# Four-direction selective scan, window attention and mixture of experts block

A Trainium2 kernel in Tile, and a series of changes to it. Each change is traced through the code, then its result is given.

For each of four images the kernel applies group norm, selective scans in four directions, a layer norm with GELU and a residual, attention, and a routed mixture of experts. Each stage is a Python generator; `Machine` keeps an estimated clock per engine and picks which pending instruction is issued next, while `Stock` hands out SBUF and PSUM tiles and takes them back after their last issued use. The vector engine runs the scans, the scalar engine computes the decays `dA`, and `fold_y` sums the 16 states of each channel with 32-row matmuls. `ydr` holds the running scan output of an image, split into two halves of 512 positions; `normal` seeds it, each `fold_y` adds one direction in the order 1, 3, 0, 2, and `tile` reads it. The hardware waits are derived from the tile accesses in the order of issue.

## The inputs

The reference program's inputs, by name, type and shape:

~~~text
x: float32 [4, 384, 32, 32]
L0_conv_x_proj_weight: float32 [4, 44, 384]
L0_conv_dt_projs_weight: float32 [4, 384, 12]
L0_conv_dt_projs_bias: float32 [4, 384]
L0_conv_A_logs: float32 [1536, 16]
L0_conv_Ds: float32 [1536]
L0_conv_ln_weight: float32 [384]
L0_conv_ln_bias: float32 [384]
L1_attn_qkv_w: float32 [384, 1152]
L1_attn_qkv_b: float32 [1152]
L1_attn_proj_w: float32 [384, 384]
L1_attn_proj_b: float32 [384]
L1_attn_gate: float32 [384]
L1_ffn_gate_w: float32 [384, 4]
L1_ffn_gate_b: float32 [4]
L1_ffn_w1: float32 [4, 384, 1536]
L1_ffn_b1: float32 [4, 1536]
L1_ffn_w2: float32 [4, 1536, 384]
L1_ffn_b2: float32 [4, 384]
~~~

## The kernel

This version passes the check below. Parts that the changes do not touch are left out, as marked.

~~~python
from contextlib import ExitStack
import numpy as np
import concourse.bass as bass
import concourse.tile as tile
from concourse import mybir
from concourse.bass import ts
from concourse.masks import make_identity
from concourse._compat import with_exitstack
F32 = mybir.dt.float32
AF = mybir.ActivationFunctionType
ALU = mybir.AluOpType
AX = mybir.AxisListType
PSUM = bass.MemoryType.PSUM
P = 128
B, D, HH, WW = 4, 384, 32, 32
L = HH * WW
T = D // P
HB = 512
NH = L // HB
KG, NS, R = 4, 16, 12
XR = R + 2 * NS
GROUPS = 32
GC = D // GROUPS
HEADS, HD, WIN = 6, 64, 64
JB = P // 32
NB = T * JB
SG = 4
NG = NS // SG
LH = L // 2
KW = WIN + P
NE, HID = 4, 4 * D
CH = 384
NCH, HT = HID // CH, CH // P
MB = 2 * L // P + NE - 1
NT = L // P
NROW, NHS, NWT = 10, 4, 8
EARLY, LATER = -6.0, 6.0
LEAD = 0.6
HID_RANK = 2
GELU_BIAS = EARLY
FAVOUR = 1.0
TILES, EPS = 3, 1e-5
CORES = 1
NEG = -1.0e30
def bcast(ap, n):
    return ap.unsqueeze(1).to_broadcast([ap.shape[0], n, ap.shape[1]])
def bcast_last(ap, n):
    return ap.unsqueeze(2).to_broadcast([ap.shape[0], ap.shape[1], n])
def flat(ap):
    return ap.rearrange("p a b -> p (a b)")
def colmajor(ap):
    return ap.rearrange("p (h w) -> p w h", w=WW)
class Stock:
    def __init__(self, m, pool, tag, n, shape):
        self.m, self.free = m, []
        self.tags, self.queue = {}, []
        self.add(pool, tag, n, shape)
    def add(self, pool, tag, n, shape):
        self.free += [(pool, f"{tag}{i}", shape, 0.0) for i in range(n)]
    def now(self, name):
        pool, tag, shape, t = self.free.pop(0)
        ap = pool.tile(shape, F32, tag=tag, name=name)
        self.tags[id(ap)] = pool, tag, shape, ap
        self.m.written[ap.tensor.name] = t, None
        return ap
    def take(self, name, rank=1, n=1):
        me = [n, rank]
        self.queue.append(me)
        self.queue.sort(key=lambda q: q[1])
        yield lambda: len(self.free) >= n and (n > 1 or self.first() is me)
        self.queue.remove(me)
        got = [self.now(name) for _ in range(n)]
        return got if n > 1 else got[0]
    def first(self):
        return next(me for me in self.queue if me[0] == 1)
    def give(self, *tiles):
        for ap in tiles:
            pool, tag, shape, ap = self.tags.pop(id(ap))
            name = ap.tensor.name
            t = max(self.m.written.pop(name)[0], self.m.read.pop(name, (0.0, None))[0])
            self.free.append((pool, tag, shape, t))
class Op:
    def __init__(self, eng, outs, ins, cost, table, size):
        self.eng, self.outs, self.ins, self.cost, self.table, self.size = eng, outs, ins, cost, table, size
        self.work = 0.0
        self.steady = False
TABLES = {AF.Exp: "exp", AF.Ln: "ln", AF.Gelu: "gelu", AF.Sqrt: "sqrt"}
TABLE_LOAD = 1.3
class Calls(list):
    def __getattr__(self, op):
        return lambda *a, **k: self.append((op, a, k))
class Engine:
    def __init__(self, m, name, real):
        self.m, self.name, self.real = m, name, real
    def __getattr__(self, op):
        return lambda *a, **k: self.run(op, a, k)
    def run(self, op, a, k):
        yield self.ask(op, a, k)
        return getattr(self.real, op)(*a, **k)
    def all(self, calls):
        asked = [self.ask(*c) for c in calls]
        outs, ins = ([ap for o in asked for ap in getattr(o, side)] for side in ("outs", "ins"))
        whole = Op(self.name, outs, ins, sum(o.cost for o in asked), None, 0)
        whole.work = sum(o.work for o in asked)
        whole.steady = asked[-1].steady
        yield whole
        for op, a, k in calls:
            getattr(self.real, op)(*a, **k)
    def ask(self, op, a, k):
        aps = [v for v in list(a) + [v for n, v in k.items() if n not in ("out", "accum_out")] if hasattr(v, "tensor")]
        if "out" in k:
            outs, ins = [k["out"]], aps
        else:
            outs, ins = aps[:1], aps[1:]
        if op == "value_load":
            outs, ins = [], aps
        if op == "tensor_tensor_reduce":
            outs, ins = outs + ins[-1:], ins[:-1]
        if k.get("accum_out") is not None:
            outs = outs + [k["accum_out"]]
        for v in list(k.values()):
            if isinstance(v, bass.IndirectOffsetOnAxis):
                ins = ins + [v.ap]
        n = max(v.free_size() if callable(v.free_size) else v.free_size for v in (outs if op == "matmul" else outs + ins))
        size, table = 0, None
        if "dma" in op:
            size = max(_nbytes(v) for v in outs + ins[:1])
            if op == "indirect_dma_start":
                size = P * D * 4
            cost = dict(pool=1.0, act=0.38, sp=0.48)[self.name]
        elif self.name == "pe":
            cost = max(n, 90) * (0.00088 if op == "transpose" else 0.00176)
            if outs[0].shape[0] == 32:
                cost = 0.108 + 0.000417 * n
            if ins[0].shape[0] < 32:
                cost *= 0.6
        elif self.name == "act":
            cost = 0.08 + 0.00085 * n + 0.1 * sum(hasattr(k.get(v), "tensor") for v in ("bias", "scale"))
            cost += 0.19 if "accum_out" in k else 0.0
            table = TABLES.get(a[2]) if op == "activation" else None
        elif self.name == "pool":
            cost = 0.1 + 0.0022 * n
        elif self.name == "sp":
            cost = 1.5
        else:
            cost = 0.17 + 0.00198 * n if "scan" in op else 0.14 + 0.00105 * n
            if n < 256 and not any(v.space == PSUM for v in outs + ins):
                cost += 0.5
        asked = Op(self.name, outs, ins, cost, table, size)
        if self.name == "pe":
            asked.steady = outs[0].shape[0] == 32
            asked.work = cost * min(ins[0].shape[0], P) / P if outs[0].shape[0] > 32 else 0.5 * cost
        return asked
def _nbytes(ap):
    n = 4
    for s in ap.shape:
        n *= s
    return n
HOP = 0.15
DMA_RATE, DMA_TIME = 0.38e6, 2.2
class Machine:
    def __init__(self, nc):
        self.clock = dict(pe=0.0, act=0.0, dve=0.0, pool=0.0, sp=0.0)
        self.busy = dict(self.clock)
        self.written, self.read = {}, {}
        self.dram, self.worked = {}, {}
        self.dma, self.table, self.t, self.reach = 0.0, None, 0.0, 0.0
        self.pending = {e: [] for e in self.clock}
        self.waiting = []
        self.pe, self.act, self.dve = Engine(self, "pe", nc.tensor), Engine(self, "act", nc.scalar), Engine(self, "dve", nc.vector)
        self.pool, self.sp = Engine(self, "pool", nc.gpsimd), Engine(self, "sp", nc.sync)
    def span(self, ap):
        lo = ap.offset
        if not isinstance(lo, int):
            return 0, 1 << 60
        return lo, lo + sum(s * (n - 1) for s, n in ap.ap) + 1
    def ready(self, op):
        t = 0.0
        for ap in op.ins:
            t = max(t, self.when(ap, op.eng, False))
        for ap in op.outs:
            t = max(t, self.when(ap, op.eng, True))
        return t
    def margin(self, op, bias):
        return MARGIN if bias and op.eng in QUEUES else 0.0
    def when(self, ap, eng, write):
        name = ap.tensor.name
        if name in self.dram:
            lo, hi = self.span(ap)
            return max([t for l, h, t, w in self.dram[name] if l < hi and lo < h and (w or write)], default=0.0)
        t, e = self.written.get(name, (0.0, None))
        t += HOP if e != eng else 0.0
        if write:
            r, e = self.read.get(name, (0.0, None))
            t = max(t, r + (HOP if e != eng else 0.0))
        return t
    def settled(self, *tiles):
        names = [ap.tensor.name for ap in tiles]
        return lambda: max(self.written.get(n, (0.0, None))[0] for n in names) <= self.t + SOON
    def account(self, op, start):
        e = op.eng
        if op.table and op.table != self.table:
            start += TABLE_LOAD
            self.table = op.table
        end = start + op.cost
        if e == "pe":
            left, end = op.cost, start
            while left > 0:
                n = int(end / WINDOW)
                f = 1.0 if op.steady or self.worked.get(n - 1, 0.0) > WINDOW / 3 else COLD
                step = min(left * f, (n + 1) * WINDOW - end + 1e-6)
                self.worked[n] = self.worked.get(n, 0.0) + op.work * step / f / op.cost
                left, end = left - step / f, end + step
        self.busy[e] += end - max(self.clock[e], start)
        self.clock[e] = end
        if op.size:
            self.dma = max(self.dma, end) + op.size / DMA_RATE
            end = max(end + DMA_TIME, self.dma + 1.0)
            e = "dma"
        for aps, log, w in ((op.ins, self.read, False), (op.outs, self.written, True)):
            for ap in aps:
                name = ap.tensor.name
                if str(ap.space) .endswith(bass.MemoryType.DRAM):
                    self.dram.setdefault(name, []).append((*self.span(ap), end, w))
                elif log.get(name, (0.0, None))[0] <= end:
                    log[name] = end, e
        self.reach = max(self.reach, end)
    def spawn(self, gen, bias=0.0, done=None):
        self.step(gen, bias, done)
    def step(self, gen, bias, done):
        while True:
            try:
                r = next(gen)
            except StopIteration:
                if done:
                    done()
                return
            if isinstance(r, Op):
                self.pending[r.eng].append([max(self.ready(r) + self.margin(r, bias), self.t), bias, r, gen, done])
                return
# ... lines 241 to 243 left out
    def together(self, gens, most, bias=0.0):
        gens, state = list(gens), dict(active=0)
        def ended():
            state["active"] -= 1
        while gens or state["active"]:
            while gens and state["active"] < most:
                state["active"] += 1
                self.spawn(gens.pop(0), bias, ended)
            yield lambda: state["active"] < (most if gens else 1)
    def choose(self, eng):
        c, now = self.pending[eng], self.clock[eng]
        t0 = max(now, min(p[0] for p in c))
        able = [p for p in c if p[0] <= t0 + 0.05]
        if eng == "act":
            same = [p for p in able if p[2].table in (None, self.table)]
            late = [p for p in able if p[2].table not in (None, self.table) and t0 - p[0] > PATIENCE]
            able = late or same or able
        best = min(able, key=lambda p: p[0] + p[1])
        return t0, best
    def run(self):
        while True:
# ... lines 265 to 278 left out
            if best is None:
                if not self.waiting or self.t > self.reach:
                    break
                self.t += 0.5
# ... lines 283 to 294 left out
PATIENCE = 3.0
SOON = 0.5
WINDOW, COLD = 3.413, 1.9
MARGIN, QUEUES = 1.0, ("sp",)
# ... lines 299 to 306 left out
):
    nc = tc.nc
    const = ctx.enter_context(tc.tile_pool(name="const", bufs=1))
    dram = ctx.enter_context(tc.tile_pool(name="dram", bufs=2, space=bass.MemoryType.DRAM))
    def const_load(src, shape, name):
        dst = const.tile(shape, F32, name=name)
        nc.sync.dma_start(dst, src)
        return dst
# ... lines 315 to 321 left out
    ag_sb = const_load(ag, [P, T], "ag_sb")
    vb_sb = const_load(vb.rearrange("(t p) -> p t", p=P), [P, T], "vb_sb")
    gw_sb = const_load(gw, [P, T, NE], "gw_sb")
    gb_sb = const_load(gb.partition_broadcast(P), [P, NE], "gb_sb")
    b2_sb = const_load(b2, [NE, D], "b2_sb")
    ident = const.tile([P, P], F32, name="ident")
    make_identity(nc, ident)
    eps = const.tile([P, 1], F32, name="eps")
    nc.vector.memset(eps, 1e-5)
    half = const.tile([P, 1], F32, name="half")
    nc.vector.memset(half, -0.5)
    dsum = const.tile([P, T], F32, name="dsum")
    nc.vector.tensor_reduce(dsum, ds_sb.rearrange("p k t -> p t k"), AX.X, ALU.add)
    fold = const.tile([P, 32], F32, name="fold")
    nc.vector.tensor_reduce(fold, ident.rearrange("p (d s) -> p d s", s=SG), AX.X, ALU.add)
    gm = const.tile([P, T, GROUPS], F32, name="gm")
    nc.gpsimd.memset(gm, 1.0 / GC)
    nc.gpsimd.affine_select(
        gm, gm, pattern=[[P, T], [-GC, GROUPS]], compare_op=ALU.is_ge, fill=0.0,
        base=0, channel_multiplier=1,
# ... lines 342 to 346 left out
    gt_sb = const.tile([GROUPS, D], F32, name="gt_sb")
# ... lines 348 to 356 left out
    mask = const.tile([P, KW], F32, name="mask")
# ... lines 358 to 366 left out
    ones = const.tile([P, P], F32, name="ones")
    nc.vector.memset(ones, 1.0)
    before = const.tile([P, P], F32, name="before")
    nc.gpsimd.memset(before, 1.0)
# ... lines 371 to 374 left out
    count = const.tile([P, MB], F32, name="count")
    count_p = const.tile([P, NT], F32, name="count_p")
    a4 = const.tile([P, KG, T, JB, NG], F32, name="a4")
    m = Machine(nc)
    ps_a = ctx.enter_context(tc.tile_pool(name="ps_a", bufs=1, space=PSUM))
    ps_b = ctx.enter_context(tc.tile_pool(name="ps_b", bufs=1, space=PSUM))
# ... lines 381 to 383 left out
    with tc.tile_pool(name="setup", bufs=1) as setup:
        count_i = setup.tile([P, MB], mybir.dt.int32, name="count_i")
        nc.gpsimd.iota(count_i, pattern=[[1, MB]], base=0, channel_multiplier=0)
        nc.vector.tensor_copy(count, count_i)
        nc.vector.tensor_scalar(count_p, count[:, :NT], float(P), None, ALU.mult)
        al_sb = setup.tile([P, KG, T, NS], F32, name="al_sb")
        nc.sync.dma_start(al_sb, alog)
        sel = setup.tile([P, JB, P], F32, name="sel_j")
# ... lines 392 to 397 left out
        own = setup.tile([P, SG], F32, name="own")
        nc.vector.tensor_reduce(own, ident.rearrange("p (d s) -> p s d", s=SG), AX.X, ALU.add)
        for j in range(JB):
            ps = banks.now("ps_al")
            pv = ps[:, : KG * T * NS]
            nc.tensor.matmul(
                pv, sel[:, j, :], al_sb.rearrange("p k t n -> p (k t n)"), start=True, stop=True
            )
            am = setup.tile([P, KG * T * NG, SG], F32, tag="am", name="am")
            nc.vector.tensor_tensor(
                am, pv.rearrange("p (f s) -> p f s", s=SG), bcast(own, KG * T * NG), ALU.mult
            )
            nc.vector.tensor_reduce(
                a4[:, :, :, j, :], am.rearrange("p (k t g) s -> p k t g s", k=KG, t=T), AX.X, ALU.add
            )
            banks.give(ps)
        nc.scalar.activation(a4, a4, AF.Exp)
        nc.vector.tensor_scalar(a4, a4, -1.0, None, ALU.mult)
    work = ctx.enter_context(tc.tile_pool(name="work", bufs=1))
    rp = ctx.enter_context(tc.tile_pool(name="rp", bufs=2))
    zs_ = Stock(m, work, "z", 7, [P, L])
    dtus, dts = (Stock(m, work, n, 4, [P, L]) for n in ("dtu", "dts"))
    bs_, cs_ = (Stock(m, work, n, 4, [P, L]) for n in ("rb", "rc"))
    rows = Stock(m, work, "row", NROW, [P, D])
    xbs, xbts, hss, ybs = (
        Stock(m, work, tag, n, [P, D]) for tag, n in (("xb", 1), ("xbt", 2), ("hs", NHS), ("yb", 1))
    )
    srows = Stock(m, work, "sr", 4 * CORES, [P, D])
    us_all = Stock(m, work, "u", 2, [P, L])
    keys = Stock(m, work, "key", 2, [P, T * KW])
    yps = Stock(m, work, "yp", 2, [P, LH])
    pts_ = Stock(m, work, "pt", 3, [P, 4 * P])
    wts = Stock(m, work, "wt", NWT, [P, T * CH])
    sts = Stock(m, rp, "st", 4, [P, 6 * NH])
    rns = Stock(m, rp, "rn", 6, [P, 4])
    bbs_ = Stock(m, rp, "bb", 3, [P, HID // P])
    udr = [dram.tile([T, P, L], F32, tag="udr", name="udr") for _ in range(B)]
    xdr = [dram.tile([KG, XR, L], F32, tag="xdr", name="xdr") for _ in range(B)]
    ydr = [dram.tile([T, JB, P // 2, LH], F32, tag="ydr", name="ydr") for _ in range(B)]
    t2dr = [dram.tile([P, T, L], F32, tag="t2dr", name="t2dr") for _ in range(B)]
    tkdr = [dram.tile([NT, P, D], F32, tag="tkdr", name="tkdr") for _ in range(B)]
    xsdr = [dram.tile([MB * P, D], F32, name="xsdr", tag=f"xs{n}", bufs=1) for n in range(2)]
    ysdr = [dram.tile([MB * P, D], F32, tag="ysdr", name="ysdr") for _ in range(B)]
    wl1 = dram.tile([NE, NCH, P, T * CH], F32, name="wl1", bufs=1)
    wl2 = dram.tile([NE, NCH, P, HT * D], F32, name="wl2", bufs=1)
    pwl = dram.tile([P, T * D], F32, name="pwl", bufs=1)
    ORDER = (1, 3, 0, 2)
    turns = [(b, ORDER[ki]) for b in range(B) for ki in range(KG)]
    blocks = [(i, t, j) for i in range(len(turns)) for t in range(T) for j in range(JB)]
    NSLOT = len(blocks) * NG
    SP = 2 * NG
    TS, IS = JB * NG, NB * NG
    AHEAD = 3
    xds, dtws, bcs, dtrs, spreads = {}, {}, {}, {}, {}
    zs, das, ready = {}, {}, set()
    have = set()
    count_of = dict(scan=0, times=0)
    pe, act, dve, pool, sp = m.pe, m.act, m.dve, m.pool, m.sp
    def place_of(s):
        return s // SP * 2 + s % 2, s % SP // 2
    def scans(n):
        return lambda: count_of["scan"] >= n
    def copy(dst, src):
        if on_vector():
            yield from dve.tensor_copy(dst, src)
        else:
            yield from act.copy(dst, src)
    def on_vector():
        lead = FAVOUR if count_of["scan"] < NSLOT else 0.1
        return m.clock["dve"] + lead < m.clock["act"]
    def prepare():
        yield scans(2)
        w = yield from wts.take("pw_sb")
        wv = w.rearrange("p (t o) -> p t o", t=T)
        yield from sp.dma_start(wv, pw.rearrange("(t p) o -> p t o", p=P))
        yield from pool.tensor_tensor(wv, wv, bcast_last(ag_sb, D), ALU.mult)
        yield from sp.dma_start(pwl, w)
        ps = yield from banks.take("ps_pb")
        mm = Calls()
        for o in range(T):
            for t in range(T):
# ... lines 479 to 481 left out
                )
        yield from pe.all(mm)
        yield from dve.tensor_tensor(pb_sb, ps[:, :T], pb_sb, ALU.add)
        banks.give(ps)
        wts.give(w)
        zero = yield from rows.take("zero")
        yield from pool.memset(zero, 0.0)
        n = 2
        for xs in xsdr:
# ... lines 491 to 508 left out
    def group_norm(b):
        yield scans(max(b * KG * IS - 80, 0))
        us_ = us_all if b else zs_
        mv = rp.tile([P, T, 2], F32, tag="mv", name="mv", bufs=1)
        def moments(t):
            u = yield from us_.take("xn")
            yield from sp.dma_start(u, x[b, ts(t, P)].rearrange("p h w -> p (h w)"))
            st = yield from sts.take("st")
            for h in range(NH):
                yield from dve.bn_stats(st[:, 6 * h : 6 * h + 6], u[:, ts(h, HB)])
            yield from dve.bn_aggr(mv[:, t, :], st)
            us_.give(u)
            sts.give(st)
        yield from m.together([moments(t) for t in range(T)], T if b == 0 else 1, EARLY)
        g = rp.tile([P, 5, T], F32, tag="g", name="g", bufs=1)
        mean, g_mean, dev, g_rstd, g_off = (g[:, n, :] for n in range(5))
        yield from dve.tensor_copy(mean, mv[:, :, 0])
        gs = rp.tile([GROUPS, 2], F32, tag="gs", name="gs")
        ps = yield from banks.take("ps_gm", 0)
        for n, src in enumerate((mean, dev)):
# ... lines 529 to 534 left out
            for o in range(T):
                yield from pe.matmul(
                    ps[:, o : o + 1], gt_sb[:, ts(o, P)], gs[:, n : n + 1], start=True, stop=True
                )
            if src is mean:
                yield from dve.tensor_copy(g_mean, ps[:, :T])
                yield from dve.tensor_tensor(dev, mean, g_mean, ALU.subtract)
                yield from dve.tensor_tensor(dev, dev, dev, ALU.mult)
                yield from dve.tensor_tensor(dev, dev, mv[:, :, 1], ALU.add)
        yield from dve.tensor_scalar(g_rstd, ps[:, :T], EPS, None, ALU.add)
        banks.give(ps)
        yield from pool.tensor_tensor(g_rstd, g_rstd, half.to_broadcast([P, T]), ALU.pow)
        yield from dve.scalar_tensor_tensor(g_off, g_mean, -1.0, g_rstd, ALU.mult, ALU.mult)
        def normal(t):
            u = yield from us_.take("un")
            yield from sp.dma_start(u, x[b, ts(t, P)].rearrange("p h w -> p (h w)"))
            yield from act.activation(
                u, u, AF.Identity, bias=g_off[:, t : t + 1], scale=g_rstd[:, t : t + 1]
            )
            yield from sp.dma_start(udr[b][t], u)
            yd = yield from zs_.take("yd")
            yield from act.activation(yd, u, AF.Copy, scale=dsum[:, t : t + 1])
            us_.give(u)
            for j in range(JB):
                yield from sp.dma_start(
                    ydr[b][t, j].rearrange("(q d) l -> d q l", q=2),
                    yd[32 * j : 32 * j + 32, :].rearrange("d (q l) -> d q l", q=2),
                )
            zs_.give(yd)
        yield from m.together([normal(t) for t in range(T)], T if b == 0 else 1, EARLY)
        have.add(("u", b))
        def project(pair):
            xos = yield from zs_.take("xo", n=2)
            for h in range(NH):
# ... lines 569 to 573 left out
                pv = ps[: 2 * XR, :]
                mm = Calls()
                for t in range(T):
                    mm.matmul(
                        pv, xw_sb[:, t, 2 * pair : 2 * pair + 2, :].rearrange("p k r -> p (k r)"),
                        uv[t], start=t == 0, stop=t == T - 1,
                    )
                yield from pe.all(mm)
                us_.give(*us)
                yield from act.copy(xos[0][: 2 * XR, ts(h, HB)], pv)
                yield from copy(
                    xos[1][: 2 * XR, :].rearrange("r (w h) -> r h w", h=HH)[:, ts(h, HH // NH), :],
                    pv.rearrange("r (h w) -> r h w", w=WW),
                )
                banks.give(ps)
# ... lines 589 to 593 left out
    def turn_loads():
        for i, (b, k) in enumerate(turns):
            yield lambda: ("x", b, k) in have and (i == 0 or (i - 1, T - 1) in dtrs)
            xd = work.tile([32 + R, HB], F32, tag="xd", name="xd")
            dtw_sb = work.tile([32 + R, D], F32, tag="dtw", name="dtw_sb")
            for h in range(NH):
                r = slice(32 * h, 32 * h + R)
                yield from sp.dma_start(xd[r], xdr[b][k, :R, ts(h, HB)])
                yield from sp.dma_start(dtw_sb[r], dtw[:, k])
            xds[i], dtws[i] = xd, dtw_sb
    def state_rows(c):
        for i, (b, k) in enumerate(turns):
            for g in range(NG):
                yield lambda: ("x", b, k) in have
                bc = yield from (cs_ if c else bs_).take("bc")
                r = R + c * NS + SG * g
                yield from sp.dma_start(
                    bc, xdr[b][k, r : r + SG, :].unsqueeze(0).to_broadcast([32, SG, L])
                )
                bcs[i, g, c] = bc
    def time_steps():
        for i, (b, k) in enumerate(turns):
            for t in range(T):
# ... lines 617 to 619 left out
                e = work.tile([P, L], F32, tag="e", name="e")
                dt = work.tile([P, L], F32, tag="dt", name="dt")
# ... lines 622 to 661 left out
                dtr = dram.tile([2, P, L], F32, tag="dtr", name="dtr", bufs=4)
# ... lines 663 to 665 left out
    def spread(c):
        for n, (i, t, j) in enumerate(blocks):
            yield lambda: (i, t) in dtrs
            dst = yield from (dtus if c else dts).take("dts")
            yield from sp.dma_start(
                dst, dtrs[i, t][c, 32 * j : 32 * j + 32, :].unsqueeze(1).to_broadcast([32, SG, L])
            )
            spreads[n, c] = dst
# ... lines 674 to 688 left out
    def decay():
        for s in range(NSLOT):
            n, g = place_of(s)
            i, t, j = blocks[n]
            yield lambda: (n, 0) in spreads
            da = yield from das_.take("dA")
            yield from act.activation(
                da, spreads[n, 0], AF.Exp, scale=a4[:, turns[i][1], t, j, g : g + 1]
            )
            das[s] = da
            if g == NG - 1:
                dts.give(spreads.pop((n, 0)))
    def times_c(s, h, on_pool):
        n, g = place_of(s)
        i = blocks[n][0]
        yield lambda: (i, g, 1) in bcs
        if on_pool:
            yield from pool.tensor_tensor(zs[s], zs[s], bcs[i, g, 1], ALU.mult)
        else:
            yield from dve.tensor_tensor(zs[s], h, bcs[i, g, 1], ALU.mult)
            das_.give(h)
        if n % NB == NB - 1:
            cs_.give(bcs.pop((i, g, 1)))
        ready.add(s)
    def scan():
        for s in range(NSLOT):
# ... lines 715 to 717 left out
            z, da = zs[s], das.pop(s)
            on_pool = count_of["times"] >= min(s + AHEAD, NSLOT) and m.clock["pool"] < m.clock["dve"] + LEAD
            h = z if on_pool else da
            if turns[i][1] >= 2:
                yield from dve.tensor_tensor_scan(
                    h[:, ::-1], da[:, ::-1], z[:, ::-1], 0.0, ALU.mult, ALU.add
                )
            else:
                yield from dve.tensor_tensor_scan(h, da, z, 0.0, ALU.mult, ALU.add)
            count_of["scan"] = s + 1
            if s % SP == 0:
                m.spawn(fold_y(n), EARLY)
            if on_pool:
                das_.give(da)
                m.spawn(times_c(s, h, True))
            else:
                yield from times_c(s, h, False)
        ended.append(True)
        yield lambda: len(das_.free) == 2
        for stock in (banks, ybank):
            stock.free.append(das_.free.pop(0))
    ended = []
    def fold_y(n):
        i, t, j = blocks[n]
        b, k = turns[i]
        rows_y = ydr[b][t, j : j + 2].rearrange("j r l -> (j r) l")
        prev = yield from yps.take("yp")
        yield from sp.dma_start(prev, rows_y)
        ps = None
        for g in range(NG):
            s = n // 2 * SP + 2 * g
            yield lambda: s in ready and s + 1 in ready
            pair = zs[s], zs[s + 1]
            yield m.settled(*pair)
            mm = Calls()
            if ps is None:
                ps = yield from banks.take("ps_y", 0)
                mm.matmul(ps, ident, prev, start=True, stop=False)
            for n_z, z in enumerate(pair):
                for h in range(2):
                    if k % 2:
                        rhs = z.rearrange("p (w h) -> p h w", h=HH)[:, ts(h, HH // 2), :]
                    else:
                        rhs = z[:, ts(h, LH)]
                    q = 32 * (2 * n_z + h)
                    mm.matmul(ps[q : q + 32, :], fold, rhs, start=False, stop=g == NG - 1)
            yield from pe.all(mm)
            zs_.give(zs.pop(s), zs.pop(s + 1))
        yield from act.copy(prev, ps)
        banks.give(ps)
        yield from sp.dma_start(rows_y, prev)
        yps.give(prev)
        folded[b] = folded.get(b, 0) + 2
        if folded[b] == KG * NB:
            have.add(("scan", b))
    folded = {}
    def three(name, src):
        yield m.settled(src)
        ps = yield from banks.take(name)
        mm = Calls()
        for t in range(T):
            mm.transpose(ps[:, ts(t, P)], src[:, ts(t, P)], ident)
        yield from pe.all(mm)
        return ps
    def norm(ps):
        rn = yield from rns.take("rn")
        st = ps[:, D : D + 6]
        mm = Calls()
        mm.bn_stats(st, ps[:, :D])
        mv = ps[:, D + 6 : D + 8]
        mm.bn_aggr(mv, st)
        mm.tensor_scalar(rn[:, 2:3], mv[:, :1], -1.0, None, ALU.mult)
        mm.tensor_scalar(rn[:, 3:], mv[:, 1:], EPS, None, ALU.add)
        yield from dve.all(mm)
        mm = Calls()
        mm.tensor_tensor(rn[:, :1], rn[:, 3:], half, ALU.pow)
        mm.tensor_tensor(rn[:, 1:2], rn[:, 2:3], rn[:, :1], ALU.mult)
        yield from pool.all(mm)
        return rn
    def normal_of(dst, ps):
        rn = yield from norm(ps)
        yield from act.activation(dst[:, :D], ps[:, :D], AF.Identity, bias=rn[:, 1:2], scale=rn[:, :1])
        banks.give(ps)
        rns.give(rn)
    def tokens(b):
        kts, vts, core, scored = {}, {}, [], set()
        scale = 1.0 / float(np.sqrt(HD))
        p = rp.tile([P, NT, NE], F32, tag="p", name="p", bufs=B)
        logits[b] = p
        def weights(name, src):
            w = yield from wts.take(name)
            yield from sp.dma_start(w.rearrange("p (t o) -> p t o", t=T), src)
            return w
        qkv = qkvw.rearrange("(t p) o -> p t o", p=P)
        wq = yield from weights("wq", qkv[:, :, :D])
        wk = yield from weights("wk", qkv[:, :, D : 2 * D])
        wv = yield from weights("wv", qkv[:, :, 2 * D :])
        wp = yield from weights("wp", pwl.rearrange("p (t o) -> p t o", t=T))
        def tile(a):
            w = yield from rows.take("yl")
            tt = yield from rows.take("tt")
            hf, r = divmod(a, NT // 2)
            for t in range(T):
                yield from sp.dma_start(
                    w[:, ts(t, P)], ydr[b][t, :, 32 * hf : 32 * hf + 32, ts(r, P)]
                )
            yield from sp.dma_start(
                tt[:, :D].rearrange("p (t l) -> p t l", t=T),
                x[b].rearrange("(t p) h w -> p t (h w)", p=P)[:, :, ts(a, P)],
            )
            ps = yield from three("ps_y0", w)
            yield from normal_of(w, ps)
            g = yield from three("ps_g", w)
            for t in range(T):
                yield from act.activation(
                    g[:, ts(t, P)], g[:, ts(t, P)], AF.Gelu,
                    bias=lnb_sb[:, t : t + 1], scale=lnw_sb[:, t : t + 1],
                )
            yield from dve.tensor_tensor(tt[:, :D], g[:, :D], tt[:, :D], ALU.add)
# ... lines 837 to 841 left out
            rows.give(w)
            yield from copy(xt[:, :D], ps[:, :D])
            banks.give(ps)
            q = yield from rows.take("q")
            yield lambda: a == 0 or a - 1 in kts
            k = yield from keys.take("k")
            kv = k.rearrange("p (t l) -> p t l", t=T)
            for n, (w, dst) in enumerate(
                ((wq, q[:, :D].rearrange("p (t l) -> p t l", t=T)), (wk, kv[:, :, WIN:]))
            ):
                ps = yield from banks.take("ps_qk")
                mm = Calls()
                for o in range(T):
                    for t in range(T):
# ... lines 856 to 858 left out
                        )
                yield from pe.all(mm)
                if not on_vector():
                    for o in range(T):
                        yield from act.activation(
                            dst[:, o, :], ps[:, ts(o, P)], AF.Identity,
                            bias=qkb_sb[:, n * T + o : n * T + o + 1],
# ... lines 866 to 893 left out
            mx = rp.tile([P, 2, HEADS], F32, tag="mx", name="mx")
            sums = rp.tile([P, HEADS], F32, tag="sums", name="sums")
# ... lines 896 to 1027 left out
    def route(b):
        p = logits.pop(b)
        ps = yield from banks.take("ps_r")
        at = [0]
        def part(*shape):
            n = int(np.prod(shape))
            v = ps[:, at[0] : at[0] + n]
            at[0] += n
            return v.rearrange("p (a b) -> p a b", a=shape[0]) if len(shape) == 2 else v
# ... lines 1037 to 1041 left out
        r = rp.tile([P, NT], F32, tag="r", name="r")
# ... lines 1043 to 1060 left out
        sel = rp.tile([P, NT, NE], F32, tag="sel", name="sel2", bufs=1)
# ... lines 1062 to 1068 left out
        accs = rp.tile([P, NT + 1, NE], F32, tag="acc", name="acc", bufs=1)
# ... lines 1070 to 1078 left out
        nb = rp.tile([P, NE], F32, tag="nb", name="nb")
# ... lines 1080 to 1087 left out
        slot = rp.tile([P, NT, NE], F32, tag="slot", name="slot", bufs=1)
# ... lines 1089 to 1091 left out
        eid = rp.tile([P, MB], mybir.dt.int32, tag="eid", name="eid")
# ... lines 1093 to 1097 left out
        place = rp.tile([P, 2, NT], F32, tag="place", name="place", bufs=1)
        gate = rp.tile([P, 2, NT], F32, tag="gate", name="gate")
        idx = rp.tile([P, 2, NT], mybir.dt.uint32, tag="idx", name="idx")
# ... lines 1101 to 1110 left out
        def scatter(a):
            tk = yield from rows.take("tks")
            yield from sp.dma_start(tk, tkdr[b][a])
            for n in range(2):
                yield from pool.indirect_dma_start(
                    out=xs, out_offset=bass.IndirectOffsetOnAxis(ap=idx[:, n, a : a + 1], axis=0),
                    in_=tk, in_offset=None,
                )
            rows.give(tk)
        yield from m.together([scatter(a) for a in range(NT)], 4, EARLY)
        routed[b] = xs, idx, p, eid, gate
    def experts(b):
        xs, idx, p, eid, gate = routed[b]
        es, bbs, xts, w1s, w2s, hids = {}, {}, {}, {}, {}, {}
        NP = NCH // 2
        left = []
        def turn_in(o, xb):
            xt = yield from xbts.take("xbt")
            ps = yield from three("ps_xb", xb)
            yield from copy(xt[:, :D], ps[:, :D])
            banks.give(ps)
            xts[o] = xt
            xbs.give(xb)
# ... lines 1134 to 1170 left out
        def gelus(o, c, ps, hs):
            for j in range(HT):
                jj = c * HT + j
                yield from act.activation(
                    hs[:, ts(j, P)], ps[:, ts(j, P)], AF.Gelu, bias=bbs[o][:, jj : jj + 1]
                )
            banks.give(ps)
            hids[o, c] = hs
            if c == NCH - 1:
                bbs_.give(bbs.pop(o))
# ... lines 1181 to 1196 left out
        def leave(o, y):
            yb = yield from ybs.take("yb")
            yield from copy(yb[:, :D], y[:, :D])
            ybank.give(y)
            yield from sp.dma_start(ysdr[b][ts(o, P), :], yb[:, :D])
            ybs.give(yb)
            left.append(o)
# ... lines 1204 to 1242 left out
    def layer1():
        for b in range(B):
            yield lambda: ("scan", b) in have
            for f in (tokens, route):
                yield lambda: f is not route or b < 2 or ("out", b - 2) in have
                yield from f(b)
    def mixture():
        for b in range(B):
            yield lambda: b in routed
            yield from experts(b)
            m.spawn(combine(b), LATER)
# ... lines 1254 to 1264 left out
def _channels(a):
    a = a.reshape(*a.shape[:-1], T, P)
    return np.moveaxis(a, -1, 0)
def kernel(**inputs):
# ... lines 1269 to 1296 left out
    for name, v in feeds.items():
        v = np.ascontiguousarray(v)
        arrays[f"in_{name}_dram"] = v
        args.append(
            nc.dram_tensor(
# ... lines 1302 to 1304 left out
    args.append(nc.dram_tensor("out_0_dram", (B, D, HH, WW), F32, kind="ExternalOutput").ap())
# ... lines 1306 to 1310 left out
~~~

## The check

Each version is built for the chip and then run in the instruction-level simulator with its race detector on. The run must end, and the outputs must be finite and agree with the reference within bounds. A version can fail by a data race (a PSUM bank conflict among them), a semaphore race, a deadlock, NaN or inf, wrong values, a read of memory that it has not written, or a refusal by the build. The simulator fills memory that was never written with NaN and refuses most reads of bytes that still belong to an earlier tile. Tile gives a tile its slot at its first write; tiles of one tag take their slots in the order in which the code first writes them, while other ready work may be reordered; a deadlock over slots is found when the kernel is built.

## Change 1, to the kernel above

~~~diff
--- before.py
+++ after.py
@@ -83,7 +83,6 @@
     def __init__(self, eng, outs, ins, cost, table, size):
         self.eng, self.outs, self.ins, self.cost, self.table, self.size = eng, outs, ins, cost, table, size
         self.work = 0.0
-        self.steady = False
 TABLES = {AF.Exp: "exp", AF.Ln: "ln", AF.Gelu: "gelu", AF.Sqrt: "sqrt"}
 TABLE_LOAD = 1.3
 class Calls(list):
@@ -100,9 +99,9 @@
     def all(self, calls):
         asked = [self.ask(*c) for c in calls]
         outs, ins = ([ap for o in asked for ap in getattr(o, side)] for side in ("outs", "ins"))
-        whole = Op(self.name, outs, ins, sum(o.cost for o in asked), None, 0)
+        table = next((o.table for o in asked if o.table), None)
+        whole = Op(self.name, outs, ins, sum(o.cost for o in asked), table, 0)
         whole.work = sum(o.work for o in asked)
-        whole.steady = asked[-1].steady
         yield whole
         for op, a, k in calls:
             getattr(self.real, op)(*a, **k)
@@ -131,7 +130,7 @@
         elif self.name == "pe":
             cost = max(n, 90) * (0.00088 if op == "transpose" else 0.00176)
             if outs[0].shape[0] == 32:
-                cost = 0.108 + 0.000417 * n
+                cost = 0.01 + 0.00022 * n
             if ins[0].shape[0] < 32:
                 cost *= 0.6
         elif self.name == "act":
@@ -148,7 +147,6 @@
                 cost += 0.5
         asked = Op(self.name, outs, ins, cost, table, size)
         if self.name == "pe":
-            asked.steady = outs[0].shape[0] == 32
             asked.work = cost * min(ins[0].shape[0], P) / P if outs[0].shape[0] > 32 else 0.5 * cost
         return asked
 def _nbytes(ap):
@@ -207,7 +205,7 @@
             left, end = op.cost, start
             while left > 0:
                 n = int(end / WINDOW)
-                f = 1.0 if op.steady or self.worked.get(n - 1, 0.0) > WINDOW / 3 else COLD
+                f = 1.0 if self.worked.get(n - 1, 0.0) > WINDOW / 3 else COLD
                 step = min(left * f, (n + 1) * WINDOW - end + 1e-6)
                 self.worked[n] = self.worked.get(n, 0.0) + op.work * step / f / op.cost
                 left, end = left - step / f, end + step
@@ -442,6 +440,7 @@
     wl2 = dram.tile([NE, NCH, P, HT * D], F32, name="wl2", bufs=1)
     pwl = dram.tile([P, T * D], F32, name="pwl", bufs=1)
     ORDER = (1, 3, 0, 2)
+    LAST_BY_COLUMNS = 3
     turns = [(b, ORDER[ki]) for b in range(B) for ki in range(KG)]
     blocks = [(i, t, j) for i in range(len(turns)) for t in range(T) for j in range(JB)]
     NSLOT = len(blocks) * NG
@@ -553,7 +552,10 @@
             )
             yield from sp.dma_start(udr[b][t], u)
             yd = yield from zs_.take("yd")
-            yield from act.activation(yd, u, AF.Copy, scale=dsum[:, t : t + 1])
+            yield from act.activation(
+                yd.rearrange("p (q w h) -> p q w h", q=2, w=WW),
+                u.rearrange("p (q h w) -> p q w h", q=2, w=WW), AF.Copy, scale=dsum[:, t : t + 1],
+            )
             us_.give(u)
             for j in range(JB):
                 yield from sp.dma_start(
@@ -752,18 +754,22 @@
             mm = Calls()
             if ps is None:
                 ps = yield from banks.take("ps_y", 0)
-                mm.matmul(ps, ident, prev, start=True, stop=False)
             for n_z, z in enumerate(pair):
                 for h in range(2):
                     if k % 2:
-                        rhs = z.rearrange("p (w h) -> p h w", h=HH)[:, ts(h, HH // 2), :]
+                        rhs = z.rearrange("p (w h) -> p w h", h=HH)[:, :, ts(h, HH // 2)]
                     else:
                         rhs = z[:, ts(h, LH)]
                     q = 32 * (2 * n_z + h)
-                    mm.matmul(ps[q : q + 32, :], fold, rhs, start=False, stop=g == NG - 1)
+                    mm.matmul(ps[q : q + 32, :], fold, rhs, start=g == 0, stop=g == NG - 1)
             yield from pe.all(mm)
             zs_.give(zs.pop(s), zs.pop(s + 1))
-        yield from act.copy(prev, ps)
+        yield from dve.tensor_tensor(prev, ps, prev, ALU.add)
+        if k == LAST_BY_COLUMNS:
+            yield from act.copy(
+                ps.rearrange("p (h w) -> p w h", w=WW), prev.rearrange("p (w h) -> p w h", w=WW)
+            )
+            yield from act.copy(prev, ps)
         banks.give(ps)
         yield from sp.dma_start(rows_y, prev)
         yps.give(prev)
~~~

The running sum in `ydr` is kept column by column within each half until turn `LAST_BY_COLUMNS`, `prev` is added on the vector engine instead of by an `ident` matmul, and the cost model is altered. Two things are to be checked: whether `yd`, `rhs` and the reordering through `ps` agree on position order at every turn, and whether each quadrant of `ps` is opened by its own `start` matmul.

Position `w*16 + h` of each half of `yd` takes position `h*32 + w` of that half of `u`, so `ydr` begins column by column. `ORDER` is `(1, 3, 0, 2)`. In turns 1 and 3 `z` runs as `w*32 + h`, and `[:, :, ts(h, HH // 2)]` yields 32 columns of 16, the order of `prev`. After the add of turn 3, `ps` position `h*32 + w` takes `prev` position `w*16 + h`, and `prev` takes all 512 back. Turns 0 and 2 then add `z[:, ts(h, LH)]` by rows, and `tile` reads by rows beside `x`. Every turn agrees.

At `g == 0` two tiles and two halves give four matmuls at `q` = 0, 32, 64 and 96, each with `start=True`; `g` = 1 to 3 accumulate and the last stops. The Trainium skill, in PSUM — Partial Sum Buffer, says a start clears only the quadrants it writes, so no quadrant disturbs another. `prev` joins once, in `dve.tensor_tensor`, with one PSUM input.

The removed `steady`, the new costs and the `table` of `all` feed only the clock estimates and the choices of issue made from them; the hardware waits follow whichever order is issued, and `Stock` takes a tile back only after its last issued use.

Verdict: it passes the check.

Result: the version passed the check.

## Change 2, to the kernel above

~~~diff
--- before.py
+++ after.py
@@ -553,7 +553,10 @@
             )
             yield from sp.dma_start(udr[b][t], u)
             yd = yield from zs_.take("yd")
-            yield from act.activation(yd, u, AF.Copy, scale=dsum[:, t : t + 1])
+            yield from act.activation(
+                yd.rearrange("p (q w h) -> p q w h", q=2, w=WW),
+                u.rearrange("p (q h w) -> p q w h", q=2, w=WW), AF.Copy, scale=dsum[:, t : t + 1],
+            )
             us_.give(u)
             for j in range(JB):
                 yield from sp.dma_start(
~~~

In `normal`, the scaled copy of `u` into `yd` now goes through rearranged views that order each half of the image by column. Two things are to be checked: whether the position order stored in `ydr` is the one in which `fold_y` adds and `tile` reads, and whether the two views cover every element of `yd` and `u` with matching shapes.

The new activation puts `u` position `h*32 + w` of a half at `yd` position `w*16 + h`, with `h` below 16 and `w` below 32. The DMAs that follow cut `yd` at 512 and store each half unchanged, so `ydr` starts column by column. `fold_y` loads that as `prev` and adds by rows in every turn: odd `k` through `"p (w h) -> p h w"` with 16 rows of 32, even `k` through `z[:, ts(h, LH)]`. `tile` takes `ts(r, P)` of a half as four image rows and pairs it with `x` at `ts(a, P)`, also by rows. Nothing between turns the seed back. The two orders coincide only where `31*h = 15*w`, at (0, 0) and (15, 31), so 510 of 512 positions per half receive another pixel's skip term `dsum * u`.

Both views have shape 128 by 2 by 32 by 16, which is 1024 elements per partition, and each names every element once. No element is left unwritten, and the copy is legal; the fault is one of position, so finite but wrong sums reach the layer norm and the output.

Verdict: it gives wrong values.

Result: the version gave wrong values.

~~~text
output 0 (4, 384, 32, 32): relative error 5.474e-01 (under 2e-2 is asked for); farthest at (1, 332, 9, 5): 4.407486915588379 for -1.0771061182022095
~~~

## Change 3, on top of change 1

~~~diff
--- before.py
+++ after.py
@@ -754,6 +754,7 @@
             mm = Calls()
             if ps is None:
                 ps = yield from banks.take("ps_y", 0)
+                mm.matmul(ps, ident, prev, start=True, stop=False)
             for n_z, z in enumerate(pair):
                 for h in range(2):
                     if k % 2:
@@ -761,14 +762,14 @@
                     else:
                         rhs = z[:, ts(h, LH)]
                     q = 32 * (2 * n_z + h)
-                    mm.matmul(ps[q : q + 32, :], fold, rhs, start=g == 0, stop=g == NG - 1)
+                    mm.matmul(ps[q : q + 32, :], fold, rhs, start=False, stop=g == NG - 1)
             yield from pe.all(mm)
             zs_.give(zs.pop(s), zs.pop(s + 1))
-        yield from dve.tensor_tensor(prev, ps, prev, ALU.add)
         if k == LAST_BY_COLUMNS:
             yield from act.copy(
-                ps.rearrange("p (h w) -> p w h", w=WW), prev.rearrange("p (w h) -> p w h", w=WW)
-            )
+                prev.rearrange("p (h w) -> p w h", w=WW), ps.rearrange("p (w h) -> p w h", w=WW)
+            )
+        else:
             yield from act.copy(prev, ps)
         banks.give(ps)
         yield from sp.dma_start(rows_y, prev)
~~~

In `fold_y` the `ident` matmul again brings `prev` into `ps`, the vector add is dropped, and the turn `LAST_BY_COLUMNS` reorders while copying `ps` to `prev`. Two things are to be checked: whether the two views of that copy map each column-ordered position to its row-ordered place, and whether the single `start=True` matmul opens all four quadrants of `ps` before any `fold` matmul accumulates.

After the last `fold` matmul of turn 3, `ps` holds each half by columns: `normal` stored `ydr` as `w*16 + h`, and turns 1 and 3 add slices of 32 columns of 16. The destination view `"p (h w) -> p w h"` and the source view `"p (w h) -> p w h"` both have shape 128 by 32 by 16, so `prev` position `h*32 + w` receives `ps` position `w*16 + h`. All 512 positions are written once. Turns 0 and 2 follow in `ORDER`, add by rows and take the plain copy, and `tile` reads by rows.

The `ident` matmul stands first in `mm` at `g` = 0 and writes all 128 partitions and 512 columns of the bank. The Trainium skill, in PSUM — Partial Sum Buffer, says a start clears the bank over the quadrants written, here all four, and sets the bits of the columns written. Its TensorE page says matmuls complete in program order. The 16 `fold` matmuls, now all `start=False`, therefore add to `prev`, once each, and no second start falls into the open groups. The copy into `prev` reads `ps`, so it waits for them.

Verdict: it passes the check.

Result: the version passed the check.

## Change 4, to the kernel above

~~~diff
--- before.py
+++ after.py
@@ -756,7 +756,7 @@
             for n_z, z in enumerate(pair):
                 for h in range(2):
                     if k % 2:
-                        rhs = z.rearrange("p (w h) -> p h w", h=HH)[:, ts(h, HH // 2), :]
+                        rhs = z.rearrange("p (w h) -> p w h", h=HH)[:, :, ts(h, HH // 2)]
                     else:
                         rhs = z[:, ts(h, LH)]
                     q = 32 * (2 * n_z + h)
~~~

For odd `k`, `fold_y` now passes `z` to the `fold` matmuls column by column within each half instead of row by row. Two things are to be checked: whether the position order of `rhs` matches that of `prev` in `ps` and of the readers of `ydr`, and whether the slice `[:, :, ts(h, HH // 2)]` selects the same half of the image as `q` denotes.

`normal` writes `yd` in the order of `u`, so each half of `ydr` holds pixel (h, w) at `h*32 + w`. `fold_y` loads it as `prev`, and the `ident` matmul places it in `ps` position for position. For `k` = 1 and 3 the scan runs along the columns, with `z` at `w*32 + h`. The new view `"p (w h) -> p w h"` with its slice has shape 128 by 32 by 16, so its element `w*16 + h` lands in column `w*16 + h` of `ps`. Pixel (1, 0) of a half then goes to column 1, where `prev` holds pixel (0, 1). The orders meet only at (0, 0) and (15, 31), so 510 of 512 positions add the wrong pixel. Turns 0 and 2 still add by rows, and `tile` reads by rows, so both odd turns stay scrambled.

The slice `ts(h, HH // 2)` on the last axis takes image rows 0 to 15 or 16 to 31 for all 32 columns, and `q = 32 * (2 * n_z + h)` names that same half. The half is right and the count of 512 fits; the order inside it yields finite, wrong sums.

Verdict: it gives wrong values.

Result: the version gave wrong values.

~~~text
output 0 (4, 384, 32, 32): relative error 1.173e-01 (under 2e-2 is asked for); farthest at (0, 217, 12, 23): 9.72937297821045 for 2.439425468444824
~~~

## Change 5, on top of change 3

~~~diff
--- before.py
+++ after.py
@@ -765,12 +765,7 @@
                     mm.matmul(ps[q : q + 32, :], fold, rhs, start=False, stop=g == NG - 1)
             yield from pe.all(mm)
             zs_.give(zs.pop(s), zs.pop(s + 1))
-        if k == LAST_BY_COLUMNS:
-            yield from act.copy(
-                prev.rearrange("p (h w) -> p w h", w=WW), ps.rearrange("p (w h) -> p w h", w=WW)
-            )
-        else:
-            yield from act.copy(prev, ps)
+        yield from act.copy(prev, ps)
         banks.give(ps)
         yield from sp.dma_start(rows_y, prev)
         yps.give(prev)
~~~

The branch on `LAST_BY_COLUMNS` in `fold_y` is removed, so every turn copies `ps` to `prev` without reordering. Two things are to be checked: whether the sum in `ydr` has the row order that turns with even `k` add in and `tile` reads, and whether the copy into `prev` is ordered after the `ident` matmul that reads it.

In the version it starts from, `normal` stores `ydr` with pixel (h, w) of a half at `w*16 + h`, and turns 1 and 3 add `z` in 32 columns of 16, the same order. The removed branch was the only line that turned the sum to `h*32 + w`. With `act.copy(prev, ps)` in every turn, `rows_y` is still by columns when turn 0 loads it. Turns 0 and 2 add `z[:, ts(h, LH)]`, which runs by rows, so column 1 of a half sums pixel (1, 0) from the seed and the two column turns with pixel (0, 1) from the row turns. `tile` then reads `ts(r, P)` as four image rows beside `x`. Only (0, 0) and (15, 31) satisfy `31*h = 15*w`; the other 510 positions of each half mix two pixels.

The `ident` matmul reads `prev` at `g` = 0, and `act.copy(prev, ps)` is issued after the matmuls of `g` = 3. It reads the `ps` they wrote and rewrites the `prev` that the `ident` matmul read, so its tracked dependences place it after all of them. That place holds; the wrong order alone spoils the output.

Verdict: it gives wrong values.

Result: the version gave wrong values.

~~~text
output 0 (4, 384, 32, 32): relative error 5.550e-01 (under 2e-2 is asked for); farthest at (0, 265, 15, 25): 7.271942138671875 for -0.5870141983032227
~~~
